# A change to a kernel

A Trainium2 kernel in Tile. Each change is traced through the code before it is run; then its result is given, and at the end why.

## The inputs

From the reference program:

~~~python
kernel_name = 'mk_prb_d1_jaxref_r4_5d60d1'
~~~

The reference program's inputs, by name, type and shape:

~~~text
L0_attn_x: float32 [2, 4096, 512]
L0_attn_W_to_kv: float32 [128, 512]
L0_attn_W_compress: float32 [64, 128]
L0_attn_ln_gamma: float32 [64]
L0_attn_ln_beta: float32 [64]
L0_attn_W_q_comp: float32 [64, 64]
L0_attn_W_kv_comp: float32 [128, 64]
L0_attn_W_comp2lat: float32 [128, 64]
L0_attn_W_out_res: float32 [512, 128]
L0_attn_b_out_res: float32 [512]
L0_ffn_router_w: float32 [16, 512]
L0_ffn_gate_w: float32 [16, 512, 256]
L0_ffn_up_w: float32 [16, 512, 256]
L0_ffn_down_w: float32 [16, 256, 512]
L0_ffn_shared_gate_w: float32 [512, 512]
L0_ffn_shared_up_w: float32 [512, 512]
L0_ffn_shared_down_w: float32 [512, 512]
~~~

## The kernel

This version passes the check below. Parts that the changes do not touch are left out, as marked.

~~~python
from contextlib import ExitStack
import concourse.bass as bass
import concourse.tile as tile
from concourse import mybir
from concourse.masks import make_identity
from concourse._compat import with_exitstack
F32 = mybir.dt.float32
I32 = mybir.dt.int32
U32 = mybir.dt.uint32
AF = mybir.ActivationFunctionType
ALU = mybir.AluOpType
AX = mybir.AxisListType
# ... lines 13 to 15 left out
ORDERED = {mybir.EngineType.PE, mybir.EngineType.DVE, mybir.EngineType.Activation}
P = 128
NB, T, D = 2, 4096, 512
NTOK = NB * T
NT = NTOK // P
NG = NTOK // 512
GPB = T // 512
NPR = T // 256
NPA = 7
DC = 64
NE, FE, FS = 16, 256, 512
TOPK = 2
EPS = 1e-5
NEG = -1e30
SCALE = 1.0 / 8.0
SB = 256
NPF = -(-(NTOK * TOPK - NE * (SB - 1)) // SB)
NBLK = (NTOK * TOPK + NE * (P - 1)) // P
NSG = NBLK - 2 * NPF
NU = NPF + NSG
NSLOT = NBLK * P
WBUFS = 3
GBUFS = 6
@with_exitstack
def tile_mla_then_moe(
    ctx: ExitStack,
    tc: tile.TileContext,
    x: bass.AP,
    W_to_kv: bass.AP,
    W_compress: bass.AP,
    ln_gamma: bass.AP,
    ln_beta: bass.AP,
    W_q_comp: bass.AP,
    W_kv_comp: bass.AP,
    W_comp2lat: bass.AP,
    W_out_res: bass.AP,
    b_out_res: bass.AP,
    router_w: bass.AP,
    gate_w: bass.AP,
    up_w: bass.AP,
    down_w: bass.AP,
    shared_gate_w: bass.AP,
    shared_up_w: bass.AP,
    shared_down_w: bass.AP,
    rope: bass.AP,
    out: bass.AP,
):
    nc = tc.nc
# ... lines 64 to 70 stand in the diff
    def psA(name):
        return ps.tile([P, 2, 512], F32, tag="A", name=name)
    def psB(name):
        return ps.tile([P, 512], F32, tag="B", name=name)
    def psO(name, second=False):
        return ps.tile([P, 512], F32, tag="T" if second else "O", name=name, bufs=1)
    keep = ctx.enter_context(tc.tile_pool(name="keep", bufs=1))
    def kept(shape, dtype, name):
        return keep.tile(shape, dtype, tag=name, name=name)
    ident = kept([P, P], F32, "ident")
    make_identity(nc, ident)
    eps_t = kept([P, 1], F32, "eps_t")
    G.memset(eps_t, EPS)
    mask = kept([P, 512], F32, "mask")
    G.memset(mask, 0.0)
    G.affine_select(out=mask[:, 384:512], in_=mask[:, 384:512], compare_op=ALU.is_ge, fill=NEG,
                    base=0, pattern=[[-1, P]], channel_multiplier=1)
    qT = [kept([P, 512], F32, f"qT{h}") for h in range(GPB)]
    kT = [kept([P, 512], F32, f"kT{h}") for h in range(GPB)]
# ... lines 90 to 106 stand in the diff
    G.memset(tri, 1.0)
    G.affine_select(out=tri, in_=tri, compare_op=ALU.is_gt, fill=0.0, base=0,
                    pattern=[[1, P]], channel_multiplier=-1)
# ... lines 110 to 116 stand in the diff
        gam = pw.tile([P, 1], F32, name="gam")
        bet = pw.tile([P, 1], F32, name="bet")
        RC = pw.tile([P, 4, NE + DC], F32, name="RC")
        Wqk = pw.tile([P, P], F32, name="Wqk")
        Wqk_r = pw.tile([P, P], F32, name="Wqk_r")
        WvT = pw.tile([P, DC], F32, name="WvT")
        b_bc = pw.tile([P, D], F32, name="b_bc")
        Wg = pw.tile([P, 4, FS], F32, name="Wg")
        Wu = pw.tile([P, 4, FS], F32, name="Wu")
        Wd = pw.tile([P, 4, D], F32, name="Wd")
        with tc.tile_pool(name="pro", bufs=1) as pro:
            rw = pro.tile([NE, D], F32, name="rw")
            S.dma_start(out=rw, in_=router_w)
            wtk = pro.tile([P, D], F32, name="wtk")
            S.dma_start(out=wtk, in_=W_to_kv)
            wcm = pro.tile([DC, P], F32, name="wcm")
            S.dma_start(out=wcm, in_=W_compress)
            wqk = pro.tile([P, 2, DC], F32, name="wqk")
            wv = pro.tile([DC, 2, DC], F32, name="wv")
            wcl = pro.tile([P, 2, DC], F32, name="wcl")
            for u in range(2):
                S.dma_start(out=wqk[0:DC, u, :], in_=W_q_comp)
                S.dma_start(out=wqk[DC:P, u, :], in_=W_kv_comp[0:DC, :])
                S.dma_start(out=wv[:, u, :], in_=W_kv_comp[DC:P, :])
                S.dma_start(out=wcl[:, u, :], in_=W_comp2lat)
                S.dma_start(out=gam[u * DC:(u + 1) * DC, :], in_=ln_gamma.unsqueeze(1))
                S.dma_start(out=bet[u * DC:(u + 1) * DC, :], in_=ln_beta.unsqueeze(1))
# ... lines 144 to 166 left out
            V.tensor_copy(WvT, pt[:, P:P + DC])
            for h in (0, DC):
                V.tensor_scalar(Wqk_r[:, h:h + 32], Wqk[:, h + 32:h + 64], -1.0, None, ALU.mult)
                V.tensor_copy(Wqk_r[:, h + 32:h + 64], Wqk[:, h:h + 32])
            pt = psB("pt_wor")
            for c in range(4):
                tr(pt[:, c * P:(c + 1) * P], wor[:, c, :], ident)
            wsum = pro.tile([P, D], F32, name="wsum")
            V.tensor_tensor(wsum, pt, wtk, ALU.add)
            pt = psB("pt_wo")
            mm(out=pt, lhsT=wcl.rearrange("p u d -> p (u d)"), rhs=wsum, start=True, stop=True)
            V.tensor_copy(WO, pt)
        with tc.tile_pool(name="p1", bufs=2) as p1:
            def load_x(g):
                t = p1.tile([P, 4, D], F32, tag="x", name=f"x{g}")
# ... lines 182 to 185 left out
            def rstd_of(mv, n, name):
                r = p1.tile([P, n], F32, tag="rstd", name=name, bufs=4)
                S.activation(r, mv[:, :, 1], AF.Sqrt, bias=eps_t)
                V.reciprocal(r, r)
                return r
            def front(g, xt):
                st = p1.tile([P, 4, 6], F32, tag="st", name=f"st{g}")
                mv = p1.tile([P, 4, 2], F32, tag="mv", name=f"mv{g}")
                for i in range(4):
# ... lines 195 to 207 stand in the diff
                nonlocal run
                j = slice(g * 4, g * 4 + 4)
                idf = p1.tile([P, 4, TOPK], F32, tag="idf", name=f"idf{g}")
                V.tensor_copy(idf, idx8[:, :, 0:TOPK])
                for k in range(TOPK):
                    V.tensor_tensor(oh[k][:, j, :], iot[:, 0:NE].unsqueeze(1).to_broadcast([P, 4, NE]),
                                    idf[:, :, k:k + 1].to_broadcast([P, 4, NE]), ALU.is_equal)
                both = p1.tile([P, 4, NE], F32, tag="both", name=f"both{g}")
                G.tensor_tensor(both, oh[0][:, j, :], oh[1][:, j, :], ALU.add)
                pt = psB(f"prk{g}")
                for u, W in enumerate((tri, ones)):
                    mm(out=pt[:, u * 64:(u + 1) * 64], lhsT=W, rhs=both.rearrange("p i e -> p (i e)"),
                       start=True, stop=True)
                sl = p1.tile([P, 4, NE], F32, tag="sl", name=f"sl{g}")
                for i in range(4):
                    V.tensor_tensor(sl[:, i, :], pt[:, i * NE:(i + 1) * NE], run, ALU.add)
                    nxt = tb.tile([P, NE], F32, tag="run", name=f"run{g}_{i}", bufs=3)
                    V.tensor_tensor(nxt, pt[:, 64 + i * NE:64 + (i + 1) * NE], run, ALU.add)
                    run = nxt
                for k in range(TOPK):
                    t = p1.tile([P, 4, NE], F32, tag="rkt", name=f"rkt{g}_{k}")
                    G.tensor_tensor(t, oh[k][:, j, :], sl, ALU.mult)
                    V.tensor_reduce(rank[k][:, j], t, AX.X, ALU.add)
            def group(g, xt, xn, cn, ahead):
                xnT = p1.tile([P, 4, 512], F32, tag="xnT", name=f"xnT{g}", bufs=1)
                for c in range(4):
                    pt = psB(f"pt{g}_{c}")
                    for i in range(4):
                        tr(pt[:, i * P:(i + 1) * P], xn[:, i, c * P:(c + 1) * P], ident)
                    (S.copy if c % 2 else V.tensor_copy)(xnT[:, c, :], pt)
                plc = psO(f"plc{g}")
                lc = plc.rearrange("p (i f) -> p i f", f=P)
                for i in range(4):
# ... lines 241 to 247 stand in the diff
                mv = p1.tile([P, 4, 2], F32, tag="mv", name=f"mvc{g}")
                for i in range(4):
                    V.bn_stats(st[:, i, :], lc[:, i, NE:NE + DC])
                    V.bn_aggr(mv[:, i, :], st[:, i, :])
                r = rstd_of(mv, 4, f"rc{g}")
                b = g // GPB
                for i in range(4):
                    V.tensor_scalar(cn[:, i, b, :], lc[:, i, NE:NE + DC], mv[:, i, 0:1], r[:, i:i + 1],
                                    ALU.subtract, ALU.mult)
                top8 = p1.tile([P, 4, 8], F32, tag="top8", name=f"top8{g}")
                idx8 = p1.tile([P, 4, 8], U32, tag="idx8", name=f"idx8{g}")
# ... lines 259 to 266 stand in the diff
                    for u, W in enumerate((Wg, Wu)):
                        for c in range(4):
                            mm(out=gu[:, u, :], lhsT=W[:, c, f * P:(f + 1) * P], rhs=xnT[:, c, :],
                               start=(c == 0), stop=(c == 3))
                    sg = p1.tile([P, 512], F32, tag="sg", name=f"sg{g}_{f}")
                    S.activation(sg, gu[:, 0, :], AF.Silu)
                    V.tensor_tensor(hT[:, f, :], sg, gu[:, 1, :], ALU.mult)
                rank_of(g, idx8)
                ac = p1.tile([P, 4, D], F32, tag="ac", name=f"ac{g}", bufs=1)
                for i in range(4):
                    pd = psO(f"pd{g}_{i}", second=(i % 2 == 0))
                    for f in range(4):
                        mm(out=pd, lhsT=hT[:, f, i * P:(i + 1) * P], rhs=Wd[:, f, :],
                           start=(f == 0), stop=(f == 3))
                    V.tensor_tensor(ac[:, i, :], pd, xt[:, i, :], ALU.add)
                nc.sync.dma_start(
                    out=acc_d[g * 512:(g + 1) * 512, :].rearrange("(i p) d -> p i d", p=P), in_=ac
                )
                return nxt
            def project(h, cn):
                cs = p1.tile([P, 2, 512], F32, tag="cs", name=f"cs{h}")
                nc.sync.dma_start(out=cs, in_=rope[:, :, h * 512:(h + 1) * 512])
                pt = psB(f"ptc{h}")
                for i in range(4):
                    tr(pt[:, i * P:(i + 1) * P], cn[:, i].rearrange("p b d -> p (b d)"), ident)
                chT = p1.tile([P, 512], F32, tag="chT", name=f"chT{h}")
                V.tensor_scalar(chT, pt, gam, bet, ALU.mult, ALU.add)
                for w, dst in ((0, qT[h]), (DC, kT[h])):
                    qk = psA(f"qk{h}_{w}")
                    for u, W in enumerate((Wqk, Wqk_r)):
                        for b in range(NB):
                            e = slice(b * DC, (b + 1) * DC)
                            mm(out=qk[e, u, :], lhsT=W[e, w:w + DC], rhs=chT[e, :], start=True, stop=True)
                    ro = p1.tile([P, 2, 512], F32, tag="ro", name=f"ro{h}_{w}")
                    V.tensor_tensor(ro, qk, cs, ALU.mult)
                    G.tensor_tensor(dst, ro[:, 0, :], ro[:, 1, :], ALU.add)
                pv = psA(f"pv{h}")
                for i in range(4):
                    for b in range(NB):
                        e = slice(b * DC, (b + 1) * DC)
                        mm(out=pv[:, b, i * DC:(i + 1) * DC], lhsT=chT[e, i * P:(i + 1) * P],
                           rhs=WvT[e, :], start=True, stop=True)
                S.copy(vv[h].rearrange("p b i d -> p b (i d)"), pv[:, :, 0:4 * DC])
            seq = [b * GPB + h for h in range(GPB) for b in range(NB)]
# ... lines 311 to 313 left out
            for n, g in enumerate(seq):
# ... lines 315 to 318 left out
                    return (t, *front(seq[n + 1], t))
                if g < GPB:
                    cn = p1.tile([P, 4, NB, DC], F32, tag="cn", name=f"cn{g}")
                cur = group(g, *cur, cn, ahead)
                if g >= GPB:
                    project(g - GPB, cn)
    waiting = []
    def exps(n, upto=None):
# ... lines 327 to 333 stand in the diff
            qb = 2 * p + i
            n = (qb + 1) * P
            nch = (n + 511) // 512
            mx = at.tile([P, NB, 8], F32, tag="mx", name=f"mx{qb}", bufs=4)
            sm = at.tile([P, NB, 4], F32, tag="sm", name=f"sm{qb}", bufs=4)
            nb = at.tile([P, NB], F32, tag="nb", name=f"nb{qb}", bufs=4)
# ... lines 340 to 360 stand in the diff
                def piece(c, b, last):
                    w = min(1024, n - c * 1024)
                    E = rows[i][c][:, b, 0:w]
                    S.activation(E, E, AF.Exp, bias=nb[:, b:b + 1], accum_out=sm[:, b, c:c + 1])
                    if last:
                        r = rl[:, :, qb]
                        V.tensor_reduce(r, sm[:, :, 0:len(rows[i])], AX.X, ALU.add)
                        V.reciprocal(r, r)
                for c in range(len(rows[i])):
                    for b in range(NB):
                        last = c == len(rows[i]) - 1 and b == NB - 1
                        waiting.append(((p, c), lambda c=c, b=b, last=last: piece(c, b, last)))
# ... lines 373 to 379 stand in the diff
                for b in range(NB):
                    mm(out=oT[b * DC:(b + 1) * DC, q0:256], lhsT=vv[j // 4][:, b, j % 4, :],
                       rhs=eT[:, b, q0:], start=(j == 0), stop=(j == n - 1))
# ... lines 383 to 389 stand in the diff
            early = max(1, M - 2)
            for m in range(M):
                exps(0, (p, (2 * m + 1) // 8))
                eTs = []
                for u in range(2):
                    j = 2 * m + u
                    i0 = 1 if j == n - 1 else 0
                    pt = psB(f"et{p}_{j}")
                    for b in range(NB):
                        for i in range(i0, 2):
                            tr(pt[:, b * 256 + i * P:b * 256 + (i + 1) * P],
                               rows[i][j // 8][:, b, (j % 8) * P:(j % 8 + 1) * P], ident)
                    eT = at.tile([P, NB, 256], F32, tag="eT", name=f"eT{p}_{j}", bufs=5)
                    (V.tensor_copy if u == 1 and alternate and m % 3 == 0 else S.copy)(
                        eT[:, :, i0 * P:], pt.rearrange("p (b q) -> p b q", b=NB)[:, :, i0 * P:])
                    eTs.append((j, (eT, i0 * P)))
                for f in more[len(more) * m // M:len(more) * (m + 1) // M]:
                    f()
                if m < early:
                    for f in steps[len(steps) * m // early:len(steps) * (m + 1) // early]:
                        f()
                exps(2)
                if late:
                    late.pop()()
# ... lines 414 to 499 stand in the diff
    def add_table(n):
        ol, oht = tabled[n]
        for i in range(4):
            mm(out=ptab[:, 0:NBLK], lhsT=ol[:, i, :], rhs=oht[:, i, :], start=(n == 0 and i == 0),
               stop=(n == fills - 1 and i == 3))
    def experts_of_units():
        fb = tb.tile([P, 1], F32, name="fb")
# ... lines 507 to 514 stand in the diff
        over = tb.tile([P, 1], F32, name="over")
        V.tensor_tensor(over, fb, ft2, ALU.is_ge)
        V.scalar_tensor_tensor(eu, over, -float(NE), eu, ALU.mult, ALU.add)
        V.tensor_scalar(eu, eu, float(NE - 1), None, ALU.min)
        pt = psB("pt_eu")
        tr(pt[0:1, 0:P], eu, ident)
        V.tensor_copy(eb, pt[0:1, 0:NU])
    units = []
    for n in range(NPF):
        units.append((n, [2 * n, 2 * n + 1]))
        if n < NSG:
            units.append((NPF + n, [2 * NPF + n]))
    flow = [(u, blk) for u, blks in units for blk in blks]
    steps2 = [flow[n:n + 2] for n in range(0, len(flow), 2)]
    weights = {}
    gathered = {}
    def fetch(u):
        e = nc.values_load(
            eb[0:1, u:u + 1], engines=[SP], min_val=0, max_val=NE - 1,
            skip_runtime_bounds_check_because="a count of at most 16 flags, held to 15 on the chip",
        )
        k = len(weights) % (WBUFS + 1)
        pool, bufs = (wx, WBUFS) if k < WBUFS else (ex, 1)
        wgu = pool.tile([P, 4, 2 * FE], F32, tag="wgu", name=f"wgu{u}", bufs=bufs)
        wdn = pool.tile([P, 2, D], F32, tag="wdn", name=f"wdn{u}", bufs=bufs)
        nc.sync.dma_start(
            out=wgu[:, :, 0:FE],
            in_=gate_w[bass.ds(e, 1), :, :].rearrange("e (c p) f -> p (e c) f", p=P))
        nc.sync.dma_start(
            out=wgu[:, :, FE:],
            in_=up_w[bass.ds(e, 1), :, :].rearrange("e (c p) f -> p (e c) f", p=P))
        nc.sync.dma_start(
            out=wdn,
            in_=down_w[bass.ds(e, 1), :, :].rearrange("e (c p) f -> p (e c) f", p=P))
        weights[u] = wgu, wdn
    def fetch_for(t, upto=NU):
        todo = steps2[t] if upto == NU else units[:upto]
        for u, _ in todo:
            if u not in weights:
# ... lines 554 to 589 stand in the diff
                x_n = gathered.pop(n)
                pt = psB(f"pxt{n}")
# ... lines 592 to 597 stand in the diff
            pg = psA(f"pg{t}")
            h = ex.tile([P, 2, FE], F32, tag="h", name=f"eh{t}")
            for v, (u, n) in enumerate(steps2[t]):
                for c in range(4):
                    mm(out=pg[:, v, :], lhsT=xt[:, v, c, :], rhs=weights[u][0][:, c, :],
                       start=(c == 0), stop=(c == 3))
            for v, (_, n) in enumerate(steps2[t]):
                sg = ex.tile([P, FE], F32, tag="sg", name=f"esg{n}")
                S.activation(sg, pg[:, v, 0:FE], AF.Silu)
                V.tensor_tensor(h[:, v, :], sg, pg[:, v, FE:], ALU.mult)
            acts[t] = h
        def h_T(t):
            h = acts[t]
            w = len(steps2[t])
# ... lines 612 to 616 left out
            hT = ex.tile([P, 4, P], F32, tag="ehT", name=f"ehT{t}")
            V.tensor_copy(hT[:, 0:2 * w].rearrange("p c t -> p (c t)"), pt[:, 0:w * FE])
            acts[t] = hT
        def down(t):
            hT = acts.pop(t)
            py = psA(f"py{t}")
            for v, (u, n) in enumerate(steps2[t]):
                for c in range(2):
                    mm(out=py[:, v, :], lhsT=hT[:, v * 2 + c, :], rhs=weights[u][1][:, c, :],
# ... lines 626 to 633 stand in the diff
            if t < len(steps2):
                fetch_for(min(t + 2, len(steps2) - 1))
# ... lines 636 to 724 stand in the diff
    'L0_attn_b_out_res', 'L0_ffn_router_w', 'L0_ffn_gate_w', 'L0_ffn_up_w', 'L0_ffn_down_w',
    'L0_ffn_shared_gate_w', 'L0_ffn_shared_up_w', 'L0_ffn_shared_down_w',
]
def _rope():
    import numpy as np
    inv = (np.float32(1.0) / np.float32(10000.0) ** (np.arange(0, DC, 2, dtype=np.float32) / np.float32(DC))).astype(np.float32)
    f = np.arange(T, dtype=np.float32)[None, :] * inv[:, None]
    c, s = np.cos(f), np.sin(f)
    return np.ascontiguousarray(np.stack([np.tile(c, (4, 1)), np.tile(s, (4, 1))], axis=1).astype(np.float32))
def kernel(**inputs):
    import numpy as np
    import concourse.bacc as bacc
    from concourse.bass_utils import run_bass_kernel_spmd as run
    nc = bacc.Bacc("TRN2", target_bir_lowering=False, num_devices=1)
    given = {name: np.ascontiguousarray(inputs[name]) for name in _INS}
    shape = given['L0_attn_x'].shape
    given['L0_attn_x'] = given['L0_attn_x'].reshape(NTOK, D)
    given['rope'] = _rope()
    arrays, args = {}, []
    for name, a in given.items():
        arrays[f"in_{name}_dram"] = a
        args.append(nc.dram_tensor(f"in_{name}_dram", a.shape, mybir.dt.from_np(a.dtype), kind="ExternalInput").ap())
    args.append(nc.dram_tensor("out_0_dram", (NTOK, D), F32, kind="ExternalOutput").ap())
    with tile.TileContext(nc) as tc:
        tile_mla_then_moe(tc, *args)
    r = run(nc, [arrays], core_ids=[0])
    return r.results[0]["out_0_dram"].reshape(shape)
~~~

## The check

Each version is built for the chip and then run in the instruction-level simulator with its race detector on. The run must end, and the outputs must be finite and agree with the reference within bounds. A version can fail by a data race, a semaphore race, a deadlock, NaN or inf, wrong values, a read of memory that it has not written, or a refusal by the build. The simulator fills memory that was never written with NaN and refuses most reads of bytes that still belong to an earlier tile. Tile gives a tile its slot at its first write; tiles of one tag take their slots in the order in which the code first writes them, while other ready work may be reordered; a deadlock over slots is found when the kernel is built.

## Change 1, to the kernel above

~~~diff
--- before.py
+++ after.py
@@ -64,7 +64,7 @@
     mm, tr = nc.tensor.matmul, nc.tensor.transpose
     V, S, G = nc.vector, nc.scalar, nc.gpsimd
     dram = ctx.enter_context(tc.tile_pool(name="dram", bufs=1, space=DRAM))
-    xn_d = dram.tile([NTOK, D], F32, name="xn_d")
+    xn_d = dram.tile([NTOK, D + TOPK], F32, name="xn_d")
     acc_d = dram.tile([NTOK, D], F32, name="acc_d")
     y_d = dram.tile([NSLOT, D], F32, name="y_d")
     ps = ctx.enter_context(tc.tile_pool(name="ps", bufs=2, space=PSUM))
@@ -90,17 +90,15 @@
     vv = [kept([P, NB, 4, DC], F32, f"vv{h}") for h in range(GPB)]
     WO = kept([P, D], F32, "WO")
     rl = kept([P, NB, 2 * NPR], F32, "rl")
-    w1 = kept([P, NT], F32, "w1")
-    w2 = kept([P, NT], F32, "w2")
     pos_all = kept([P, TOPK, NT], U32, "pos_all")
     pos = [pos_all[:, k] for k in range(TOPK)]
     table = kept([P, NBLK], U32, "table")
+    choice = kept([P, NBLK], F32, "choice")
     eb = kept([1, NU], I32, "eb")
     iot = kept([P, NBLK], F32, "iot")
     G.iota(iot, pattern=[[1, NBLK]], base=0, channel_multiplier=0, allow_small_or_imprecise_dtypes=True)
     at = ctx.enter_context(tc.tile_pool(name="at", bufs=2))
-    rt = tc.tile_pool(name="rt", bufs=1)
-    tb = rt.__enter__()
+    tb = ctx.enter_context(tc.tile_pool(name="rt", bufs=1))
     ones = tb.tile([P, P], F32, name="ones")
     G.memset(ones, 1.0)
     tri = tb.tile([P, P], F32, name="tri")
@@ -110,7 +108,6 @@
     oh = [tb.tile([P, NT, NE], F32, name=f"oh{k}") for k in range(TOPK)]
     ranks = tb.tile([P, TOPK, NT], F32, name="ranks")
     rank = [ranks[:, k] for k in range(TOPK)]
-    top2 = tb.tile([P, NT, TOPK], F32, name="top2")
     run = tb.tile([P, NE], F32, name="run0")
     G.memset(run, 0.0)
     with tc.tile_pool(name="p1w", bufs=1) as pw:
@@ -195,13 +192,10 @@
                     V.bn_stats(st[:, i, :], xt[:, i, :])
                     V.bn_aggr(mv[:, i, :], st[:, i, :])
                 r = rstd_of(mv, 4, f"rx{g}")
-                xn = p1.tile([P, 4, D], F32, tag="xn", name=f"xn{g}")
-                for i in range(4):
-                    V.tensor_scalar(xn[:, i, :], xt[:, i, :], mv[:, i, 0:1], r[:, i:i + 1],
+                xn = p1.tile([P, 4, D + TOPK], F32, tag="xn", name=f"xn{g}")
+                for i in range(4):
+                    V.tensor_scalar(xn[:, i, 0:D], xt[:, i, :], mv[:, i, 0:1], r[:, i:i + 1],
                                     ALU.subtract, ALU.mult)
-                nc.sync.dma_start(
-                    out=xn_d[g * 512:(g + 1) * 512, :].rearrange("(i p) d -> p i d", p=P), in_=xn
-                )
                 G.tensor_tensor(xt, xt, b_bc.unsqueeze(1).to_broadcast([P, 4, D]), ALU.add)
                 return (xn,)
             def rank_of(g, idx8):
@@ -241,7 +235,6 @@
                     for c in range(4):
                         mm(out=lc[:, i, 0:NE + DC], lhsT=xnT[:, c, i * P:(i + 1) * P], rhs=RC[:, c, :],
                            start=(c == 0), stop=(c == 3))
-                j0 = g * 4
                 lg = p1.tile([P, 4, NE], F32, tag="lg", name=f"lg{g}")
                 V.tensor_copy(lg, lc[:, :, 0:NE])
                 st = p1.tile([P, 4, 6], F32, tag="st", name=f"stc{g}")
@@ -259,8 +252,18 @@
                 for i in range(4):
                     V.max(out=top8[:, i, :], in_=lg[:, i, :])
                     V.max_index(out=idx8[:, i, :], in_max=top8[:, i, :], in_values=lg[:, i, :])
-                G.tensor_copy(top2[:, j0:j0 + 4, :], top8[:, :, 0:TOPK])
+                dl = p1.tile([P, 4, 1], F32, tag="dl", name=f"dl{g}")
+                V.tensor_tensor(dl, top8[:, :, 1:2], top8[:, :, 0:1], ALU.subtract)
+                S.activation(dl, dl, AF.Exp)
+                ww = p1.tile([P, 4, 1], F32, tag="ww", name=f"ww{g}")
+                V.tensor_scalar(ww, dl, 1.0, None, ALU.add)
+                V.reciprocal(ww, ww)
+                V.tensor_copy(xn[:, :, D:D + 1], ww)
+                V.tensor_tensor(xn[:, :, D + 1:D + 2], dl, ww, ALU.mult)
                 nxt = ahead()
+                nc.sync.dma_start(
+                    out=xn_d[g * 512:(g + 1) * 512, :].rearrange("(i p) d -> p i d", p=P), in_=xn
+                )
                 hT = p1.tile([P, 4, 512], F32, tag="hT", name=f"hT{g}", bufs=1)
                 for f in range(4):
                     gu = psA(f"gu{g}_{f}")
@@ -327,7 +330,10 @@
         while waiting and (n > 0 or (upto is not None and any(k <= upto for k, _ in waiting))):
             waiting.pop(0)[1]()
             n -= 1
-    def score_steps(ring, p):
+    def bank_pair(name):
+        t = psA(name)
+        return t[:, 0, :], t[:, 1, :]
+    def score_steps(E_tile, p, banks=bank_pair):
         rows = ([], [])
         steps = []
         for i in range(2):
@@ -340,21 +346,21 @@
             def chunk(c, i=i, qb=qb, n=n, nch=nch, mx=mx, sm=sm, nb=nb):
                 w = min(512, n - c * 512)
                 if c % 2 == 0:
-                    rows[i].append(ring.tile([P, NB, 1024], F32, tag="E", name=f"E{qb}_{c}"))
+                    rows[i].append(E_tile(p, f"E{qb}_{c}"))
                 E = rows[i][c // 2]
-                sc = psA(f"s{qb}_{c}")
+                sc = banks(f"s{qb}_{c}")
                 q = qT[p // 2][:, (qb % 4) * P:(qb % 4 + 1) * P]
                 for b in range(NB):
                     e = slice(b * DC, (b + 1) * DC)
-                    mm(out=sc[:, b, 0:w], lhsT=q[e, :], rhs=kT[c][e, 0:w], start=True, stop=True)
+                    mm(out=sc[b][:, 0:w], lhsT=q[e, :], rhs=kT[c][e, 0:w], start=True, stop=True)
                 o = (c % 2) * 512
                 for b in range(NB):
                     dst, m = E[:, b, o:o + w], mx[:, b, c:c + 1]
                     if c == nch - 1:
-                        V.tensor_tensor_reduce(out=dst, in0=sc[:, b, 0:w], in1=mask[:, 512 - w:], scale=SCALE,
+                        V.tensor_tensor_reduce(out=dst, in0=sc[b][:, 0:w], in1=mask[:, 512 - w:], scale=SCALE,
                                                scalar=NEG, op0=ALU.add, op1=ALU.max, accum_out=m)
                     else:
-                        V.tensor_scalar(dst, sc[:, b, 0:w], SCALE, None, ALU.mult, ALU.max, accum_out=m)
+                        V.tensor_scalar(dst, sc[b][:, 0:w], SCALE, None, ALU.mult, ALU.max, accum_out=m)
                 if c < nch - 1:
                     return
                 V.tensor_reduce(nb, mx[:, :, 0:nch], AX.X, ALU.max, negate=True)
@@ -373,7 +379,7 @@
             for c in range(nch):
                 steps.append(lambda c=c, chunk=chunk: chunk(c))
         return rows, steps
-    def attention(ring, first, last, rows, extras, alternate):
+    def attention(E_tile, first, last, rows, extras, alternate):
         late = []
         def products(p, oT, eTs, n):
             for j, (eT, q0) in eTs:
@@ -383,7 +389,7 @@
             if eTs[-1][0] == n - 1:
                 V.tensor_copy(qT[p // 2][:, (p % 2) * 256:(p % 2 + 1) * 256], oT[:, 0:256])
         for p in range(first, last):
-            nxt, steps = score_steps(ring, p + 1) if p + 1 < last else (None, [])
+            nxt, steps = score_steps(E_tile, p + 1) if p + 1 < last else (None, [])
             oT = psO(f"oT{p}", alternate and p % 2 == 1)
             more = extras(p)
             n, M = 2 * p + 2, p + 1
@@ -414,86 +420,96 @@
                 late.append(lambda p=p, oT=oT, eTs=eTs, n=n: products(p, oT, eTs, n))
             rows = nxt
         late.pop()()
+    ring_k = ctx.enter_context(tc.tile_pool(name="rk", bufs=4))
     on_way = tc.tile_pool(name="wx", bufs=1)
     wx = on_way.__enter__()
-    ring_a = tc.tile_pool(name="ra", bufs=8)
+    ring_a = tc.tile_pool(name="ra", bufs=4)
     ra_ = ring_a.__enter__()
+    def E_of(pool, name):
+        return pool.tile([P, NB, 1024], F32, tag="E", name=name)
+    def E_first(p, name):
+        return E_of(ring_k if p % 2 else ra_, name)
+    assert NPA % 2 == 1
     in_order = tc.manual_schedule(engines=ORDERED)
     in_order.__enter__()
-    rows, todo = score_steps(ra_, 0)
+    rows, todo = score_steps(E_first, 0)
     for f in todo:
         f()
     exps(9)
-    tok = tb.tile([P, NT], F32, name="tok")
+    tok = tb.tile([P, TOPK, NT], F32, name="tok")
     pid = tb.tile([P, 1], F32, name="pid")
     G.iota(pid, pattern=[[1, 1]], base=0, channel_multiplier=1, allow_small_or_imprecise_dtypes=True)
-    G.iota(tok, pattern=[[P, NT]], base=0, channel_multiplier=1, allow_small_or_imprecise_dtypes=True)
-    cnt_i = tb.tile([P, NE], I32, name="cnt_i")
-    V.tensor_copy(cnt_i, run)
-    V.tensor_scalar(cnt_i, cnt_i, SB.bit_length() - 1, None, ALU.logical_shift_right)
-    fr = tb.tile([P, 2, NE], F32, name="fr")
-    V.tensor_copy(fr[:, 0, :], cnt_i)
-    rem = tb.tile([P, NE], F32, name="rem")
-    V.scalar_tensor_tensor(rem, fr[:, 0, :], -float(SB), run, ALU.mult, ALU.add)
-    V.tensor_scalar(cnt_i, rem, float(P - 1), None, ALU.add)
-    V.tensor_scalar(cnt_i, cnt_i, P.bit_length() - 1, None, ALU.logical_shift_right)
-    V.tensor_copy(fr[:, 1, :], cnt_i)
-    ca = tb.tile([P, 2, NE], F32, name="ca")
-    cb = tb.tile([P, 2, NE], F32, name="cb")
-    V.tensor_copy(ca, fr)
-    s = 1
-    while s < NE:
-        V.tensor_copy(cb[:, :, 0:s], ca[:, :, 0:s])
-        V.tensor_tensor(cb[:, :, s:], ca[:, :, s:], ca[:, :, 0:NE - s], ALU.add)
-        ca, cb = cb, ca
-        s *= 2
+    G.iota(tok, pattern=[[1, TOPK], [TOPK * P, NT]], base=0, channel_multiplier=TOPK, allow_small_or_imprecise_dtypes=True)
     ft2 = tb.tile([P, 1], F32, name="ft2")
-    V.tensor_scalar(ft2, ca[:, 0, NE - 1:NE], 2.0, None, ALU.mult)
-    exc = tb.tile([P, 2, NE], F32, name="exc")
-    V.tensor_tensor(exc, ca, fr, ALU.subtract)
     code = tb.tile([P, NE], F32, name="code")
-    V.scalar_tensor_tensor(code, fr[:, 0, :], 128.0, exc[:, 0, :], ALU.mult, ALU.add)
-    off = tb.tile([P, NE], F32, name="off")
-    V.scalar_tensor_tensor(off, fr[:, 0, :], -2.0, exc[:, 1, :], ALU.mult, ALU.add)
-    V.tensor_scalar(off, off, ft2, None, ALU.add)
-    V.scalar_tensor_tensor(code, code, 256.0, off, ALU.mult, ALU.add)
+    sums = [tb.tile([P, 2, NE], F32, name=f"sums{u}") for u in range(2)]
     codes = tb.tile([P, TOPK, NT], F32, name="codes")
-    for k in range(TOPK):
-        (V if k == 0 else G).tensor_tensor(oh[k], oh[k], code.unsqueeze(1).to_broadcast([P, NT, NE]), ALU.mult)
-    for k in range(TOPK):
-        V.tensor_reduce(codes[:, k, :], oh[k], AX.X, ALU.add)
-    ci = tb.tile([P, TOPK, NT], U32, name="ci")
-    V.tensor_copy(ci, codes)
-    part = tb.tile([P, TOPK, NT], U32, name="part")
-    field = []
-    for shift, bits in ((15, 7), (8, 7), (0, 8)):
-        V.tensor_scalar(part, ci, shift, (1 << bits) - 1, ALU.logical_shift_right, ALU.bitwise_and)
-        f_k = tb.tile([P, TOPK, NT], F32, name=f"field{shift}")
-        V.tensor_copy(f_k, part)
-        field.append(f_k)
-    fF, fA, fB = field
-    V.scalar_tensor_tensor(fF, fF, float(SB), ranks, ALU.mult, ALU.is_le)
-    V.scalar_tensor_tensor(fB, fA, -2.0, fB, ALU.mult, ALU.add)
-    V.tensor_tensor(fB, fB, fF, ALU.mult)
-    V.scalar_tensor_tensor(fA, fA, float(SB), ranks, ALU.mult, ALU.add)
-    V.scalar_tensor_tensor(fA, fB, float(P), fA, ALU.mult, ALU.add)
-    V.tensor_copy(pos_all, fA)
     lo = tb.tile([P, TOPK, NT], F32, name="lo")
     hi = tb.tile([P, TOPK, NT], F32, name="hi")
-    V.tensor_scalar(part, pos_all, P - 1, None, ALU.bitwise_and)
-    V.tensor_copy(lo, part)
-    V.tensor_scalar(part, pos_all, 7, None, ALU.logical_shift_right)
-    V.tensor_copy(hi, part)
+    def offsets():
+        cnt_i = tb.tile([P, NE], I32, name="cnt_i")
+        V.tensor_copy(cnt_i, run)
+        V.tensor_scalar(cnt_i, cnt_i, SB.bit_length() - 1, None, ALU.logical_shift_right)
+        fr = tb.tile([P, 2, NE], F32, name="fr")
+        V.tensor_copy(fr[:, 0, :], cnt_i)
+        rem = tb.tile([P, NE], F32, name="rem")
+        V.scalar_tensor_tensor(rem, fr[:, 0, :], -float(SB), run, ALU.mult, ALU.add)
+        V.tensor_scalar(cnt_i, rem, float(P - 1), None, ALU.add)
+        V.tensor_scalar(cnt_i, cnt_i, P.bit_length() - 1, None, ALU.logical_shift_right)
+        V.tensor_copy(fr[:, 1, :], cnt_i)
+        ca, cb = sums
+        V.tensor_copy(ca, fr)
+        s = 1
+        while s < NE:
+            V.tensor_copy(cb[:, :, 0:s], ca[:, :, 0:s])
+            V.tensor_tensor(cb[:, :, s:], ca[:, :, s:], ca[:, :, 0:NE - s], ALU.add)
+            ca, cb = cb, ca
+            s *= 2
+        V.tensor_scalar(ft2, ca[:, 0, NE - 1:NE], 2.0, None, ALU.mult)
+        exc = tb.tile([P, 2, NE], F32, name="exc")
+        V.tensor_tensor(exc, ca, fr, ALU.subtract)
+        V.scalar_tensor_tensor(code, fr[:, 0, :], 128.0, exc[:, 0, :], ALU.mult, ALU.add)
+        off = tb.tile([P, NE], F32, name="off")
+        V.scalar_tensor_tensor(off, fr[:, 0, :], -2.0, exc[:, 1, :], ALU.mult, ALU.add)
+        V.tensor_scalar(off, off, ft2, None, ALU.add)
+        V.scalar_tensor_tensor(code, code, 256.0, off, ALU.mult, ALU.add)
+        sums[:] = [ca, cb]
+    def offsets_of_tokens():
+        for k in range(TOPK):
+            (V if k == 0 else G).tensor_tensor(oh[k], oh[k], code.unsqueeze(1).to_broadcast([P, NT, NE]), ALU.mult)
+        for k in range(TOPK):
+            V.tensor_reduce(codes[:, k, :], oh[k], AX.X, ALU.add)
+    def slots():
+        ci = tb.tile([P, TOPK, NT], U32, name="ci")
+        V.tensor_copy(ci, codes)
+        part = tb.tile([P, TOPK, NT], U32, name="part")
+        field = []
+        for shift, bits in ((15, 7), (8, 7), (0, 8)):
+            V.tensor_scalar(part, ci, shift, (1 << bits) - 1, ALU.logical_shift_right, ALU.bitwise_and)
+            f_k = tb.tile([P, TOPK, NT], F32, name=f"field{shift}")
+            V.tensor_copy(f_k, part)
+            field.append(f_k)
+        fF, fA, fB = field
+        V.scalar_tensor_tensor(fF, fF, float(SB), ranks, ALU.mult, ALU.is_le)
+        V.scalar_tensor_tensor(fB, fA, -2.0, fB, ALU.mult, ALU.add)
+        V.tensor_tensor(fB, fB, fF, ALU.mult)
+        V.scalar_tensor_tensor(fA, fA, float(SB), ranks, ALU.mult, ALU.add)
+        V.scalar_tensor_tensor(fA, fB, float(P), fA, ALU.mult, ALU.add)
+        V.tensor_copy(pos_all, fA)
+        V.tensor_scalar(part, pos_all, P - 1, None, ALU.bitwise_and)
+        V.tensor_copy(lo, part)
+        V.tensor_scalar(part, pos_all, 7, None, ALU.logical_shift_right)
+        V.tensor_copy(hi, part)
     ptab = psO("ptab", second=True)
     def fill_table(n):
         j, k = n // TOPK * 4, n % TOPK
-        ol = ra_.tile([P, 4, P], F32, tag="ol", name=f"ol{n}", bufs=2)
+        ol = ra_.tile([P, 4, P], F32, tag="ol", name=f"ol{n}", bufs=3)
         V.tensor_tensor(ol, iot[:, 0:P].unsqueeze(1).to_broadcast([P, 4, P]),
                         lo[:, k, j:j + 4].unsqueeze(2).to_broadcast([P, 4, P]), ALU.is_equal)
         oht = ra_.tile([P, 4, NBLK], F32, tag="oht", name=f"oht{n}", bufs=3)
         V.tensor_tensor(oht, iot.unsqueeze(1).to_broadcast([P, 4, NBLK]),
                         hi[:, k, j:j + 4].unsqueeze(2).to_broadcast([P, 4, NBLK]), ALU.is_equal)
-        G.tensor_tensor(oht, oht, tok[:, j:j + 4].unsqueeze(2).to_broadcast([P, 4, NBLK]), ALU.mult)
+        G.tensor_tensor(oht, oht, tok[:, k, j:j + 4].unsqueeze(2).to_broadcast([P, 4, NBLK]), ALU.mult)
         tabled.append((ol, oht))
     tabled = []
     fills = NT // 4 * TOPK
@@ -507,8 +523,8 @@
         V.tensor_scalar(fb, pid, float(NPF), None, ALU.add)
         V.scalar_tensor_tensor(fb, pid, 2.0, fb, ALU.mult, ALU.min)
         ends = tb.tile([P, 2 * NE], F32, name="ends")
-        V.tensor_scalar(ends[:, 0:NE], ca[:, 0, :], 2.0, None, ALU.mult)
-        V.tensor_scalar(ends[:, NE:], ca[:, 1, :], ft2, None, ALU.add)
+        V.tensor_scalar(ends[:, 0:NE], sums[0][:, 0, :], 2.0, None, ALU.mult)
+        V.tensor_scalar(ends[:, NE:], sums[0][:, 1, :], ft2, None, ALU.add)
         V.tensor_scalar(ends, ends, fb, None, ALU.is_le)
         eu = tb.tile([P, 1], F32, name="eu")
         V.tensor_reduce(eu, ends, AX.X, ALU.add)
@@ -554,36 +570,36 @@
                 fetch(u)
     def gather_for(t):
         for _, n in steps2[t] if t < len(steps2) else []:
-            x_n = wx.tile([P, D], F32, tag="xg", name=f"xg{n}", bufs=GBUFS)
+            x_n = wx.tile([P, D + TOPK], F32, tag="xg", name=f"xg{n}", bufs=GBUFS)
             G.indirect_dma_start(
                 out=x_n, out_offset=None, in_=xn_d,
                 in_offset=bass.IndirectOffsetOnAxis(ap=table[:, n:n + 1], axis=0))
             gathered[n] = x_n
-    def choice_weights():
-        V.tensor_tensor(w1, top2[:, :, 1], top2[:, :, 0], ALU.subtract)
-        S.activation(w2, w1, AF.Exp)
-        V.tensor_scalar(w1, w2, 1.0, None, ALU.add)
-        V.reciprocal(w1, w1)
-        V.tensor_tensor(w2, w2, w1, ALU.mult)
-    filling = [lambda: fill_table(0)]
+    def table_done():
+        both = tb.tile([P, NBLK], U32, name="both")
+        V.tensor_copy(both, ptab[:, 0:NBLK])
+        V.tensor_scalar(table, both, 1, None, ALU.logical_shift_right)
+        V.tensor_scalar(both, both, 1, None, ALU.bitwise_and)
+        V.tensor_copy(choice, both)
+    filling = [offsets, experts_of_units, lambda: fetch_for(0, WBUFS), offsets_of_tokens, slots]
+    filling += [lambda: fill_table(0), lambda: fill_table(1)]
     for n in range(fills):
-        if n + 1 < fills:
-            filling.append(lambda n=n: fill_table(n + 1))
+        if n + 2 < fills:
+            filling.append(lambda n=n: fill_table(n + 2))
         filling.append(lambda n=n: add_table(n))
-    filling.append(lambda: V.tensor_copy(table, ptab[:, 0:NBLK]))
-    filling[6:6] = [experts_of_units, lambda: fetch_for(0, WBUFS)]
-    filling += [lambda: [gather_for(t) for t in range(GBUFS // 2)], choice_weights]
+    filling += [table_done, lambda: [gather_for(t) for t in range(GBUFS // 2)]]
     macros = NPA * (NPA + 1) // 2 - NPA
     def fill(p):
         k = len(filling)
         done = p * (p + 1) // 2
         return filling[k * done // macros:k * (done + p + 1) // macros]
-    attention(ra_, 0, NPA, rows, fill, False)
+    attention(E_first, 0, NPA, rows, fill, False)
     ring_a.__exit__(None, None, None)
     with tc.tile_pool(name="ex", bufs=2) as ex:
         fetch_for(1)
         xts = {}
         acts = {}
+        slot_w = {}
         def x_T(t):
             xt = ex.tile([P, 2, 4, P], F32, tag="xt", name=f"xt{t}")
             for v, (_, n) in enumerate(steps2[t]):
@@ -592,6 +608,10 @@
                 for c in range(4):
                     tr(pt[:, c * P:(c + 1) * P], x_n[:, c * P:(c + 1) * P], ident)
                 V.tensor_copy(xt[:, v].rearrange("p c t -> p (c t)"), pt)
+                w = ex.tile([P, 1], F32, tag="sw", name=f"sw{n}", bufs=10)
+                V.tensor_tensor(w, x_n[:, D + 1:D + 2], x_n[:, D:D + 1], ALU.subtract)
+                V.scalar_tensor_tensor(w, w, choice[:, n:n + 1], x_n[:, D:D + 1], ALU.mult, ALU.add)
+                slot_w[n] = w
             xts[t] = xt
         def gate_up(t):
             xt = xts.pop(t)
@@ -626,8 +646,11 @@
                        start=(c == 0), stop=(c == 1))
             for v, (_, n) in enumerate(steps2[t]):
                 y = ex.tile([P, D], F32, tag="y", name=f"y{n}", bufs=4)
-                S.copy(y, py[:, v, :])
+                S.activation(y, py[:, v, :], AF.Copy, scale=slot_w.pop(n))
                 S.dma_start(out=y_d[n * P:(n + 1) * P, :], in_=y)
+        rows, todo = score_steps(E_first, NPA, lambda name: [psB(f"{name}_{b}") for b in range(NB)])
+        half = len(todo) // 2
+        t0 = len(steps2) - 2 - len(todo)
         for t in range(2):
             x_T(t)
         for t in range(len(steps2) + 1):
@@ -636,89 +659,70 @@
                 if t:
                     gather_for(t - 1 + GBUFS // 2)
                 gate_up(t)
+            if t0 <= t < t0 + len(todo):
+                todo[t - t0]()
             if t:
                 down(t - 1)
+            if t == t0 + half or t == t0 + len(todo):
+                exps(99)
             if t + 2 < len(steps2):
                 x_T(t + 2)
             if t < len(steps2):
                 h_T(t)
-    in_order.__exit__(None, None, None)
     on_way.__exit__(None, None, None)
-    rt.__exit__(None, None, None)
+    rb_ = ctx.enter_context(tc.tile_pool(name="rb", bufs=8))
     fin = ctx.enter_context(tc.tile_pool(name="fin", bufs=2))
-    rb_ = ctx.enter_context(tc.tile_pool(name="rb", bufs=12))
-    def rows_of(t, p):
-        return [t[b * T + p * 256:b * T + (p + 1) * 256, :].rearrange("(i p) d -> p i d", p=P)
-                for b in range(NB)]
+    given = []
+    def E_rest(p, name):
+        given.append(name)
+        return E_of(rb_ if (len(given) - 1) % 12 < 8 else ring_k, name)
+    parts = {}
     def load_parts(p):
-        ac = fin.tile([P, NB, 2, D], F32, tag="ac", name=f"fac{p}")
-        for b, r in enumerate(rows_of(acc_d, p)):
-            nc.sync.dma_start(out=ac[:, b], in_=r)
-        ys = {}
+        if p >= NPR:
+            return
+        tiles = {}
         for i in range(2):
             for b in range(NB):
-                for k in range(TOPK):
-                    t = fin.tile([P, D], F32, tag=f"fy{k}", name=f"fy{p}_{i}_{b}_{k}", bufs=6)
-                    j = b * (NT // NB) + 2 * p + i
-                    G.indirect_dma_start(
-                        out=t, out_offset=None, in_=y_d,
-                        in_offset=bass.IndirectOffsetOnAxis(ap=pos[k][:, j:j + 1], axis=0))
-                    ys[i, b, k] = t
-        return ac, ys
-    def combine_steps(p, parts):
-        ac, ys = parts
-        def project(i):
-            qb = 2 * p + i
-            po = psA(f"po{qb}")
-            for b in range(NB):
-                e = slice(b * DC, (b + 1) * DC)
-                mm(out=po[:, b, :], lhsT=qT[p // 2][e, (qb % 4) * P:(qb % 4 + 1) * P], rhs=WO[e, :],
-                   start=True, stop=True)
-            for b in range(NB):
-                a = ac[:, b, i, :]
-                V.scalar_tensor_tensor(a, po[:, b, :], rl[:, b, qb:qb + 1], a, ALU.mult, ALU.add)
-        def add(i, b):
-            j = b * (NT // NB) + 2 * p + i
-            a = ac[:, b, i, :]
-            V.scalar_tensor_tensor(a, ys[i, b, 0], w1[:, j:j + 1], a, ALU.mult, ALU.add)
-            V.scalar_tensor_tensor(a, ys[i, b, 1], w2[:, j:j + 1], a, ALU.mult, ALU.add)
-            if i == 1:
-                nc.sync.dma_start(out=rows_of(out, p)[b], in_=ac[:, b])
-        return [lambda: project(0), lambda: add(0, 0), lambda: add(0, 1),
-                lambda: project(1), lambda: add(1, 0), lambda: add(1, 1)]
-    rows, todo = score_steps(rb_, NPA)
-    for f in todo:
-        f()
-    exps(99)
+                j = b * (NT // NB) + 2 * p + i
+                t = fin.tile([P, D], F32, tag="ac", name=f"fac{j}", bufs=12)
+                nc.sync.dma_start(out=t, in_=acc_d[j * P:(j + 1) * P, :])
+                tiles[i, b] = j, t
+        for k in range(TOPK):
+            for j, t in tiles.values():
+                G.indirect_dma_start(
+                    out=t, out_offset=None, in_=y_d,
+                    in_offset=bass.IndirectOffsetOnAxis(ap=pos[k][:, j:j + 1], axis=0),
+                    compute_op=ALU.add)
+        parts[p] = tiles
+    def combine(p, i):
+        if i == 0:
+            load_parts(p + 2)
+        qb = 2 * p + i
+        po = psA(f"po{qb}")
+        for b in range(NB):
+            e = slice(b * DC, (b + 1) * DC)
+            mm(out=po[:, b, :], lhsT=qT[p // 2][e, (qb % 4) * P:(qb % 4 + 1) * P], rhs=WO[e, :],
+               start=True, stop=True)
+        for b in range(NB):
+            j, a = parts[p][i, b]
+            V.scalar_tensor_tensor(a, po[:, b, :], rl[:, b, qb:qb + 1], a, ALU.mult, ALU.add)
+            nc.sync.dma_start(out=out[j * P:(j + 1) * P, :], in_=a)
     done = list(range(NPA))
-    parts = {done[0]: load_parts(done[0])}
-    def combine(c, then):
-        fs = combine_steps(c, parts.pop(c))
-        first = fs[0]
-        def start():
-            if then is not None:
-                parts[then] = load_parts(then)
-            first()
-        return [start] + fs[1:]
-    def sums(p):
-        out_ = []
-        for _ in range(2):
+    def sums_of(p):
+        steps = [lambda: None] * 6 if p == NPA else []
+        for _ in range(1 if p == NPA else 2):
             if done:
                 c = done.pop(0)
-                then = c + 1 if c + 1 < NPR else None
-                out_ += [lambda k=k, c=c, then=then: step_of(c, then, k) for k in range(6)]
+                steps += [lambda c=c, i=i: combine(c, i) for i in range(2)]
         done.append(p)
-        return out_
-    started = {}
-    def step_of(c, then, k):
-        if k == 0:
-            started[c] = combine(c, then)
-        started[c][k]()
-    with tc.manual_schedule(engines=ORDERED):
-        attention(rb_, NPA, NPR, rows, sums, True)
-        for c in done:
-            for k in range(6):
-                step_of(c, c + 1 if c + 1 < NPR else None, k)
+        return steps
+    for p in range(2):
+        load_parts(p)
+    attention(E_rest, NPA, NPR, rows, sums_of, True)
+    for c in done:
+        for i in range(2):
+            combine(c, i)
+    in_order.__exit__(None, None, None)
 _INS = [
     'L0_attn_x', 'L0_attn_W_to_kv', 'L0_attn_W_compress', 'L0_attn_ln_gamma', 'L0_attn_ln_beta',
     'L0_attn_W_q_comp', 'L0_attn_W_kv_comp', 'L0_attn_W_comp2lat', 'L0_attn_W_out_res',
~~~

### Trace

1. The hunks in order.
- `xn_d` grows to D+2 columns.
- `w1`, `w2` and `top2` go; `choice` [P, NBLK] comes; the `rt` pool now lives to the end.
- `front` writes `xn[:, i, 0:D]`; its store moves into `group`.
- `group` computes both weights into columns D and D+1, and stores after `ahead()`.
- `score_steps` and `attention` take `E_tile`, and `score_steps` a `banks` function.
- Rings: `rk` (4), `ra` (4), later `rb` (8), replacing `ra` (8) and `rb` (12).
- `tok` becomes 2*token+k; offset work becomes functions in `filling`; `ol` bufs 2 to 3.
- `table_done` splits id and choice; `x_T` builds `sw`; `down` scales by it.
- Block NPA is scored inside the expert loop with `psB` pairs.
- The tail gathers with `compute_op=ALU.add` into `ac` (12), and one manual schedule covers everything.

2. Does the moved store leave a stale `xn` slot? With bufs=2, `ahead()` writes the next `xn` before this one's store. The slot it needs belongs to the previous group, whose store was issued in that group. Columns D and D+1 are written by two V instructions before the store: `V.tensor_copy(xn[:, :, D:D+1], ww)` and the multiply. All 514 columns are therefore written, and this closes.

3. Is the coded id right? `pattern=[[1, TOPK], [TOPK * P, NT]]` with multiplier 2 gives k + 256j + 2p = 2(128j+p)+k. The maximum is 16383, exact in fp32. Shift by 1 gives the token, and AND 1 gives k. A padding slot holds 0, meaning token 0 with choice 0, which is a valid row. `w = (w2-w1)*choice + w1` selects properly.

4. Are new names written before reads? `sums[:] = [ca, cb]` puts the inclusive sums in `sums[0]`. `offsets` precedes `experts_of_units`, then `fetch_for`, `offsets_of_tokens`, `slots` and the fills. `eb` is written before `fetch_for(0, WBUFS)`. At most three `ol`/`oht` pairs are live (n, n+1, n+2), against 3 buffers. This closes.

5. Scaling with `S.activation(y, py[:, v, :], AF.Copy, scale=slot_w.pop(n))`: the Trainium skill's ScalarE page allows a per-partition [128,1] scale and PSUM input. `sw` has 10 buffers, two per step, and `x_T` runs two or so steps ahead of `down`, so about 6 to 8 are live. Closed.

6. The accumulating gathers are issued on G, and the Trainium skill's DMA page allows accumulation only there. It warns that another access to the same bytes must wait for the earlier DMA. Here the load, the two gathers and the V read touch one tile `t`, a dependency Tile orders with semaphores. Destination elements are named once per DMA. Closed.

7. Early rings. Tiles of a block: each i needs ceil((2p+i+1)*128/1024). Blocks 0–3 need 2, blocks 4–7 need 4. Even blocks go to `ra` (4), odd ones to `rk` (4). Block 6 replaces block 4 during attention 5, and block 7 replaces block 5 in `rk` after attention 5. No block waits for a tile still needed. The `psB` pair for block 7 takes both B buffers and frees them by V reads in the same chunk. Closed.

8. The late ring. `E_rest` sends tile index k to `rb` if k%12 < 8, else to `ring_k`. Blocks 8–11 need 6 tiles each, blocks 12–15 need 8. Indices: block 8: 0–5; 9: 6–11; 10: 12–17; 11: 18–23; 12: 24–31; 13: 32–39; 14: 40–47. Within a block, all of i=0 comes first, then i=1. Release follows column: transposes of `rows[i][j // 8]` free c0 after m=3, c1 after m=7, c2 after m=11, c3 at the end. Question: does every tile find a slot in its own pool in time, with V and PE held in program order?

9. Block 12 during attention 11: all eight go to `rb`. Block 11 holds 18 and 19 there (i=0, c0 and c1), so 6 are free. Steps: 14, M=12, early=10. The seventh tile is at step 11 (m=8), the eighth at step 13 (m=9). Tiles 18 and 19 are free after m=3 and m=7. Closed.

10. Block 13 during attention 12: 32–35 go to `ring_k`, free since block 11. 36–39 go to `rb`, full with block 12. Steps: 14, early=11. Those four start at steps 7, 9, 11, 13, at m=6, 7, 9, 10. The c0 pair is free after m=3 and the c1 pair after m=7. Closed.

11. Block 14 during attention 13. 40–43 have residues 4–7 and go to `rb`, where block 13 holds only 36–39, so four are free. 44–47 have residues 8–11 and go to `ring_k`, whose four slots hold 32–35: block 13, i=0, c0 to c3. Both qb 28 and 29 have nch=8, so 16 steps; M=14, early=12. Counts 16(m+1)//12: m=5 8, m=6 9, m=7 10, m=8 12, m=9 13, m=10 14, m=11 16. Tile 44 is at step 8 (m=6) and takes c0. Tile 45 is at step 10 (m=8) and takes c1. Tile 46 is at step 12 (m=9) and needs c2's slot, tile 34, read by transposes up to j=23, at m=11. The four freed `rb` slots of i=1 cannot serve it.

12. Can PE reach m=11 while V waits? V is stopped at step 12's first write of `E`, so that step's `psA` tile is not released. At m=10, `more` has 4 entries (`done` holds two before p=13: 7, 6, 5, 4, 3, 2 after p=7 to 12). 4*10//14=2 and 4*11//14=3, so `combine(c, 0)` runs there; its `po` takes the second `psA` buffer, released only by V. Then step 13, also at m=10, needs a third `psA` for its matmuls. `psA` has 2 buffers from `ps` (bufs=2). PE stops before the m=11 transposes that release tile 34. V waits for PE, and PE waits for V.

13. Could anything go around? `ORDERED` holds PE, DVE and Activation, and `in_order` is exited only at the end, so neither PE nor V can be reordered. The former single ring of 12 let tile 46 take either freed c1 slot after m=7, so the same step closed there; the split into 8 and 4 is what removes that.

14. Forecast: the cycle at block 14, tile 46, depends only on static counts and is certain under the manual order. The build finds slot cycles before any simulation. The remaining doubt is a space total that cannot be formed because lines are left out. The new values and ids trace as correct. A deadlock is forecast.

Verdict before the run: it deadlocks (chance of passing: 6 in 100).

### Result

The version deadlocked.

~~~text
DeadlockException: Deadlock detected!
Tile fac30_13062 (needed by I-13063, InstDMACopy from kernel.py::688) is waiting for a slot of tag 'ac' of pool 'fin' (bufs=12); all of that tag's slots are held by fac24_12277, fac25_12281, fac26_12505, fac27_12509, fac28_12738, fac29_12742, fac56_12279, fac57_12283, fac58_12507, fac59_12511, fac60_12740, fac61_12744.
Tile E29_4_12714 (needed by I-12718, InstTensorScalarPtr from kernel.py::363) is waiting for a slot of tag 'E' of pool 'rk' (bufs=4); all of that tag's slots are held by E26_4_12112, E26_6_12159, E29_0_12630, E29_2_12681.
Tile s29_5_12777 (needed by I-12778, InstMatmult from kernel.py::355) is waiting for a slot of tag 'A' of pool 'ps' (bufs=2); all of that tag's slots are held by po24_12770, s29_4_12715.
If the tiles on a line above must be live at the same time, raise bufs= for their tag or give some of them another tag.
  line 752, in kernel: with tile.TileContext(nc) as tc:
~~~

## Trying a fix

Step 11 found it. E29_4 is tile 46; `rk` holds E26_4 and E26_6 (34, 35) besides E29_0 and E29_2. po24 and s29_4 fill `psA`, as in step 12; fac30 only queues behind. `len(given) % 12` must yield to a choice by release order.

~~~diff
--- before.py
+++ after.py
@@ -675,6 +675,7 @@
     given = []
     def E_rest(p, name):
-        given.append(name)
-        return E_of(rb_ if (len(given) - 1) % 12 < 8 else ring_k, name)
+        given.append(p)
+        k = given.count(p) - 1
+        return E_of(ring_k if p > NPA + 1 and k in (2, 3) else rb_, name)
     parts = {}
     def load_parts(p):
~~~

From block 9 on, each block puts tiles 2 and 3 in `rk`, two of its four slots. Blocks 13 to 15 start in two free `rb` slots; their second rows take the previous block's c0 and c1 pairs, all in `rb`, freed after m=3 and m=7. Block 8 stays in `rb`; block 9 needs its c0 pair at m=5 and m=6. No space is added. A later value fault or race, hidden so far by the build's stop, remains possible. Chance of passing: 87 in 100.

The patched version passed the check.

The run confirms that the new placement closes the cycle and that no fault lay hidden behind it for this check; the patched version was not run on a chip. It cures the fault and keeps the split. In the forecast, "its c0 pair" means block 8's. That is the price: block 9's last two tiles now wait for block 8's first column, where the former count gave them free `rk` slots. More `bufs` for `rk` was not tried, and alone it would leave a fault in block 15. Under the former count all eight of its tiles go to `rb`, where block 14's first row holds four slots, the last of them until m=14, while block 15's eighth tile is first written at m=12.

## Why change 1 failed

The deciding rule is that a slot belongs to its pool: a freed slot of `rb` cannot serve a tile sent to `rk`, and attention frees tiles by column, not in the order in which a running count hands them out. It comes from the code and the message. Before the change, the single ring with `bufs=12` protected these lines, since any freed slot served any tile.

On a chip. The build stops while the instructions are being ordered, so no program exists and nothing reaches a chip.

The trace in hindsight. The forecast was right, by the right cause; steps 11 and 12 decided it, and their counts hold but for one number of slots, given next.

A false phrase, step 11: "The four freed `rb` slots of i=1". By m=9 only columns 0 and 1 of i=1 have been read to the end, so two are freed. The conclusion holds, since neither can serve a tile sent to `rk`. Step 1's "one manual schedule covers everything" is too wide: `in_order` is entered only after the first phase, the loop over `seq`, has been written.

As to step 14's open point on space, the patched version keeps the same pools and passed, so they fit. The values and ids of steps 3 to 6 were not run in the failing version; the patched version leaves those lines alone and agreed with the reference. Step 7's `psB` claim is not contradicted.

To carry over. When one ring of tiles is split over two pools, simulate which slots of each pool are free at every tile's first write, in the order tiles are last read; a total that fits does not show that each pool fits. Under a fixed engine order, also count the PSUM buffers held by the step that waits and by the work that the other engines start behind it.
